# A change to a kernel

A Trainium2 kernel in raw Bass. Each change is traced through the code before it is run; then its result is given, and at the end why.

## The inputs

From the reference program:

~~~python
kernel_name = 'mk_conv_attn_hybrid_d2_conv_nchw256_r4_00a84d'
~~~

The reference program's inputs, by name, type and shape:

~~~text
x: float32 [4, 64, 16, 16]
L0_conv_Wg: float32 [32, 64]
L0_conv_bg: float32 [32]
L0_conv_Wt: float32 [32, 64]
L0_conv_bt: float32 [32]
L0_conv_Wp: float32 [32, 64]
L0_conv_bp: float32 [32]
L0_conv_Wo: float32 [64, 32]
L0_conv_bo: float32 [64]
L1_attn_W_attn: float32 [64, 192]
L1_attn_W_proj: float32 [64, 64]
L1_ffn_Wr: float32 [64, 8]
L1_ffn_br: float32 [8]
L1_ffn_W1: float32 [8, 64, 64]
L1_ffn_b1: float32 [8, 64]
L1_ffn_g1: float32 [8, 64]
L1_ffn_be1: float32 [8, 64]
L1_ffn_m1: float32 [8, 64]
L1_ffn_v1: float32 [8, 64]
L1_ffn_W2: float32 [8, 64, 64]
L1_ffn_b2: float32 [8, 64]
L1_ffn_g2: float32 [8, 64]
L1_ffn_be2: float32 [8, 64]
L1_ffn_m2: float32 [8, 64]
L1_ffn_v2: float32 [8, 64]
L1_ffn_Wo: float32 [8, 64, 64]
L1_ffn_bo: float32 [8, 64]
~~~

## The kernel

This version passes the check below. Parts that the changes do not touch are left out, as marked.

~~~python
from contextlib import ExitStack
import numpy as np
import concourse.bass as bass
from concourse import mybir
F32 = mybir.dt.float32
F32R = mybir.dt.float32r
BF16 = mybir.dt.bfloat16
ALU = mybir.AluOpType
ACT = mybir.ActivationFunctionType
X = mybir.AxisListType.X
P = 128
MASKED = -3.0e38
EPS_LN = 1e-5
EPS_BN = 1e-3
SHAPES = dict(B=4, C=64, CI=32, E=8)
ROWS = {"conv": SHAPES["C"] + 1}
ROLE_THETA, ROLE_PHI, ROLE_Q, ROLE_K = range(4)
PACKS = {
    "conv": (("th4", 256), ("vx", 129), ("g", 65), ("woT", 64)),
    "ident": (("ident", 128), ("roles", 4), ("experts", 8)),
    "attn": (("qk", 256), ("v", 64), ("proj", 64), ("causal", 128), ("bn", 40)),
    "ffn": (("w1", 512), ("w2", 512), ("wo", 256), ("wr", 8), ("br", 8), ("bo", 128)),
}
def columns(pack):
    at, start = {}, 0
    for name, n in PACKS[pack]:
        at[name] = slice(start, start + n)
        start += n
    return at, start
def laid_out(inputs):
    w = {n: np.asarray(inputs[n]) for n in inputs}
    C, CI, E = SHAPES["C"], SHAPES["CI"], SHAPES["E"]
# ... lines 33 to 37 left out
    B, N = w["x"].shape[0], w["x"].shape[2] * w["x"].shape[3]
# ... lines 39 to 45 left out
    e = np.arange(E)
    v["experts"][:] = p[:, None] % E == np.where(e // 2 % 2, e ^ 1, e)
    v = packs["conv"][1]
    for i, n in enumerate("tp"):
# ... lines 50 to 65 left out
    v["proj"][0:C, :] = w["L1_attn_W_proj"]
    v["causal"][:] = np.where(p[None, :] > p[:, None], MASKED, 0.0)
    for i in range(2):
        for j, n in enumerate(("g", "b", "m", "v", "be")):
# ... lines 70 to 88 left out
def conv_attention_moe(nc, a):
    B, C, H, W = a["out"].shape
    N = H * W
    CI, E = SHAPES["CI"], SHAPES["E"]
    NB = N // P
    HEADS, HS = 4, C // 4
    PAIRS = E * C // P
    assert (B, C, N, CI, NB, E, PAIRS) == (4, 64, 256, 32, 2, 8, 4)
    SB = 2
    HW = 2 * HS
    CX = 2 * C + 1
    with ExitStack() as ctx:
        def sb(name, shape, dt=F32):
            return ctx.enter_context(nc.sbuf_tensor(name, shape, dt))
        def ps(name, shape):
            return ctx.enter_context(nc.psum_tensor(name, shape, F32))
        def sem(name):
            return ctx.enter_context(nc.semaphore(name))
# ... lines 107 to 126 left out
        causal_bf = sb("causal_bf", [P, P], BF16)
        ones_r = sb("ones_r", [P, P], F32R)
        ones_f = sb("ones_f", [P, P])
        bn_var = sb("bn_var", [P, 2, PAIRS])
# ... lines 131 to 139 left out
        def per_batch(name, shape, dt=F32):
            return [sb(f"{name}{b}", shape, dt) for b in range(B)]
        def two(name, shape, dt=F32):
            return [sb(f"{name}{i}", shape, dt) for i in range(2)] * (B // 2)
        x1 = sb("x1", [C + 1, B, N])
        f_tmp = per_batch("f_tmp", [P, 2, N], F32R)
        th_s = per_batch("th_s", [P, N], F32R)
        ph_s = per_batch("ph_s", [P, N], F32R)
        vx = per_batch("vx", [P, NB, CX])
        m1 = per_batch("m1", [P, NB])
        diag1 = per_batch("diag1", [P, NB, P], F32R)
        p1 = per_batch("p1", [P, NB, N])
        r1 = per_batch("r1", [P, NB])
        t1 = per_batch("t1", [P, NB, C])
# ... lines 154 to 179 left out
        gwT = sb("gwT", [2 * E, N], F32R)
        cw = sb("cw", [P, N])
        h2 = sb("h2", [P, PAIRS, B * N])
        o_sb = sb("o_sb", [P, B // SB, N])
        A = ps("A", [P, 3, 512])
        PR = [ps(f"PR{i}", [P, 512]) for i in range(2)]
        Q = [ps(f"Q{i}", [P, 512]) for i in range(2)]
        M = ps("M", [P, 512])
        sums = [A[:, 2, 0:N], M[:, N:2 * N]]
        pv1 = [A[:, (b + 1) % 2, 0:NB * (C + 1)].rearrange("p (n c) -> p n c", n=NB) for b in range(B)]
        vps = Q[0][:, 0:NB * C]
        pv2 = M[:, N:2 * N]
        uT = M[:, 0:N]
        yTps = M[0:C, N:2 * N]
        x_in = [sem(f"x_in{i}") for i in range(2)]
        conv_in, ident_in, attn_in, ffn_in, out_done = map(
            sem, ("conv_in", "ident_in", "attn_in", "ffn_in", "out_done"))
        warm_ok = sem("warm_ok")
        filled = sem("filled")
        v_const = sem("v_const")
        vx_w, vxw_ok = sem("vx_w"), sem("vxw_ok")
        bn_step, bn_pow, wr_ok, sel_ok = map(sem, ("bn_step", "bn_pow", "wr_ok", "sel_ok"))
        f_ps, vx_ps, f_rnd, f_split, vx_ok = map(sem, ("f_ps", "vx_ps", "f_rnd", "f_split", "vx_ok"))
        s1_ps, m1_ok, d1_ok, s1t_ps, p1_ok, pv1_ps, r1_ok, t1_ok = map(
            sem, ("s1_ps", "m1_ok", "d1_ok", "s1t_ps", "p1_ok", "pv1_ps", "r1_ok", "t1_ok"))
        for i, l in enumerate(ln):
            for n in ("stats", "aggr", "eps", "pow", "xs", "T", "TT"):
                l["s_" + n] = sem(f"ln{i}_s_{n}")
        q_ps, k_ps, v_ps, q_rnd, k_rnd, k_split, q_ok, k_ok, v_ok = map(
            sem, ("q_ps", "k_ps", "v_ps", "q_rnd", "k_rnd", "k_split", "q_ok", "k_ok", "v_ok"))
        s2a_ps, s2b_ps, m2_ok, d2a_ok, d2b_ok, s2t_ps, p2_ok = map(
            sem, ("s2a_ps", "s2b_ps", "m2_ok", "d2a_ok", "d2b_ok", "s2t_ps", "p2_ok"))
        pv2_ps, u_ok, uT_ps, r2_ok, y2_ok, yT_ps, y_ok, pj_ps, t2_ok = map(
            sem, ("pv2_ps", "u_ok", "uT_ps", "r2_ok", "y2_ok", "yT_ps", "y_ok", "pj_ps", "t2_ok"))
        rows_done = sem("rows_done")
        layer_ps, relu_ok = ([sem(f"{name}{s}") for s in range(3)] for name in ("layer_ps", "relu_ok"))
        aff_ok = [sem(f"aff_ok{s}") for s in range(2)]
        xsum_ok = sem("xsum_ok")
        g_ps, g_step, g_exp, g_ok, gT_ps, gT_ok, wb_ps, cw_ps, cw_ok = map(
            sem, ("g_ps", "g_step", "g_exp", "g_ok", "gT_ps", "gT_ok", "wb_ps", "cw_ps", "cw_ok"))
        gated, l3_ps, o_ok = map(sem, ("gated", "l3_ps", "o_ok"))
        FILL = {"loads": 10, 1: 1, 2: 1}
        CONV_STEPS = 4
        KEYS_ON_PE = 1
        ATTN_SLOT = {4: 4, 5: 5, 5.1: 5, 5.2: 5, 5.3: 5, 5.5: 6, 5.6: 6, 6: 7, 6.1: 7, 6.2: 7, 7: 8, 7.1: 8, 8: 9, 8.1: 9, 8.15: 9, 9.9: 10, 8.2: 9,
                     8.25: 9, 9: 10, 9.1: 10, 10: 11, 10.2: 11}
        FFN_SLOT = {11.0: 13, 11.1: 13, 11.2: 14, 11.3: 15, 12.0: 16, 12.1: 16, 12.2: 16, 12.3: 16, 13.0: 16}
        FFN_PIECES = {11.0: (0, 0, 0), 11.1: (0, 0, 1), 11.2: (0, 0, 2), 11.3: (0, 0, 3),
                      12.0: (0, 1, 0), 12.1: (0, 1, 1), 12.2: (0, 1, 2), 12.3: (0, 1, 3), 13.0: (1, 0, 0)}
        SLOTS = 1 + ATTN_SLOT[10] + 2 * (B - 1)
        def slot_of(step, b):
            if step in FFN_SLOT:
                return FFN_SLOT[step] if b == 0 else None
            if step in (0.9, 1):
                return b + 1 if (b < 2) == (step == 1) else None
            if step in (10, 10.2) and (b == 2) != (step == 10.2):
                return None
            if step in (8.15, 8.25, 9.9) and b < B - 1:
                return None
            if step < CONV_STEPS:
                return int(step) + b
            return ATTN_SLOT[step] + 2 * b
        def schedule(*order):
            for slot in range(SLOTS):
                for step in order:
                    for b in range(B):
                        if slot_of(step, b) == slot:
                            yield step, b
        def diagonal(engine, out, m):
            n = m.shape[1]
            return engine.tensor_tensor(out, neg_ident[:, :].unsqueeze(1).to_broadcast([P, n, P]),
                                        m.unsqueeze(2).to_broadcast([P, n, P]), ALU.mult)
        def own_columns(v2_b, start):
            return v2_b[:, :, :, start:start + HS]
        SETS = [(0, 1), (2,), (3,)]
        SCORE_BANKS = [A[:, i, :] for i in range(2)]
        LAYER_BANKS = {(0, 0): (PR, PR), (0, 1): (SCORE_BANKS, PR), (1, 0): (SCORE_BANKS, PR), (1, 1): (SCORE_BANKS, PR),
                       (2, 0): (Q, PR), (2, 1): (Q, PR)}
        AFFINE = {0: (1, 3), 1: (0, 1), 2: ()}
        def order_of(s, i, q):
            return 2 * PAIRS // 2 * (q // 2) + 2 * i + q % 2 if s == 2 else PAIRS * i + q
        def layer(s, i, q):
            return order_of(s, i, q), LAYER_BANKS[s, i][q // 2][q % 2][:, 0:len(SETS[s]) * N]
        def finished(s, i, q):
            if i and q in AFFINE[s]:
                return aff_ok[s], AFFINE[s].index(q) + 1
            if s == 2:
                return relu_ok[s], order_of(s, i, q) + 1
            return relu_ok[s], PAIRS * i + len([p for p in range(q + 1) if not (i and p in AFFINE[s])])
        def columns_of(s):
            return slice(SETS[s][0] * N, (SETS[s][-1] + 1) * N)
        block = ctx.enter_context(nc.Block())
        @block.sync
        def _(sp):
            sp.dma_start(x1[:, 0, :], a["x1"][:, 0, :]).then_inc(x_in[0], 16)
            sp.dma_start(x1[:, 1:B, :], a["x1"][:, 1:B, :]).then_inc(x_in[1], 16)
            sp.dma_start(packs["attn"][:, :], a["pack_attn"]).then_inc(attn_in, 16)
            sp.dma_start(packs["ffn"][:, :], a["pack_ffn"]).then_inc(ffn_in, 16)
            ov = a["out"].rearrange("(s t) c h w -> s (t c) (h w)", t=SB)
            for s in range(B // SB):
                sp.wait_ge(o_ok, s + 1)
                sp.dma_start(ov[s], o_sb[:, s, :]).then_inc(out_done, 16)
            sp.wait_ge(out_done, 16 * (B // SB))
        @block.gpsimd
        def _(pool):
            pool.memset(ones_f[:, :], 1.0).then_inc(filled, 1)
            pool.memset(half[:, :], -0.5).then_inc(filled, 1)
            for i in range(2):
                pool.memset(own_columns(v2[i], HS), 1.0).then_inc(filled, 1)
            def root(i, b):
                pool.wait_ge(ln[i]["s_eps"], b + 1)
                pool.tensor_tensor(ln[i]["rs"][b][:, :], ln[i]["var"][b][:, :], half[:, 0:NB],
                                   ALU.pow).then_inc(ln[i]["s_pow"], 1)
            for step, b in schedule(9, 6, 10, 10.2, 7, 3, 0.9, 1):
                if step in (0.9, 1):
                    if b == 0:
                        pool.wait_ge(v_const, 2)
                        pool.wait_ge(filled, 2)
                    pool.wait_ge(m1_ok, b + 1)
                    diagonal(pool, diag1[b][:, :, :], m1[b][:, :]).then_inc(d1_ok, 1)
                if step == 3:
                    root(0, b)
                if step == 7 and b == 0:
                    pool.wait_ge(bn_step, 1)
# ... lines 304 to 313 left out
                if step in (10, 10.2) and 0 < b < B - 1:
                    pool.wait_ge(ln[1]["s_TT"], b + 1)
                    if b > 1:
                        pool.wait_ge(xsum_ok, b - 1)
                    first = (x2T[:, 0, :] if b == 1 else xsum[b - 2][:, :])
                    pool.tensor_tensor(xsum[b - 1][:, :], first, x2T[:, b, :],
                                       ALU.add).then_inc(xsum_ok, 1)
        @block.scalar
        def _(act):
            act.dma_start(packs["conv"][:, :], a["pack_conv"]).then_inc(conv_in, 16)
            act.dma_start(packs["ident"][:, :], a["pack_ident"]).then_inc(ident_in, 16)
            def copy(out, in_):
                return act.activation(out, in_, ACT.Copy)
            act.wait_ge(vx_w, 1)
            copy(conv_vx[:, 0:C], Q[1][0:C + 1, 0:C]).then_inc(vxw_ok, 1)
            def relu(s, i, q):
                n, bank = layer(s, i, q)
                out = (h2 if i else h1)[:, q, columns_of(s)]
                act.wait_ge(layer_ps[s], n + 1)
                act.activation(out, bank, ACT.Relu, bias=bn_c[:, i, q:q + 1],
                               scale=bn_s[:, i, q:q + 1]).then_inc(relu_ok[s], 1)
            def xT_copy(i, b, out, bank):
                act.wait_ge(ln[i]["s_T"], b + 1)
                copy(out, bank[:, 0:N]).then_inc(ln[i]["s_TT"], 1)
            for step, b in schedule(8, 10.2, 11.3, 0, 0.1, 2, 5.1, 5.2, 10, 8.2, 5, 11.0, 11.1, 5.6, 7, 11.2, 12.0, 12.2, 4):
                if step == 0:
                    act.wait_ge(f_ps, b + 1)
                    copy(f_tmp[b][:, :, :], Q[b % 2][:, :].rearrange("p (t n) -> p t n", t=2)).then_inc(f_rnd, 1)
                if step == 0.1:
                    act.wait_ge(vx_ps, b + 1)
                    copy(vx[b][:, :, :], PR[0][:, 0:NB * CX].rearrange("p (n c) -> p n c", n=NB)).then_inc(vx_ok, 1)
                if step == 2:
                    act.wait_ge(s1t_ps, b + 1)
                    act.activation(p1[b][:, :, :], Q[(b + 1) % 2][:, :].rearrange("p (n i) -> p n i", n=NB),
                                   ACT.Exp).then_inc(p1_ok, 1)
                if step == 4:
                    xT_copy(0, b, xT[b][:, :], Q[1] if b else PR[1])
                if step == 5:
                    act.wait_ge(v_ps, b + 1)
                    act.wait_ge(filled, 3 + b % 2)
                    if b > 1:
                        act.wait_ge(pv2_ps, b - 1)
                    copy(own_columns(v2[b], 0), vps.rearrange("p (n h d) -> p n h d", n=NB, h=HEADS)).then_inc(v_ok, 1)
                if step == 5.1:
                    if b > 1:
                        act.wait_ge(q_ok, b - 1)
                    act.wait_ge(q_ps, b + 1)
                    copy(qk_tmp[b][:, 0, :], PR[0][:, :]).then_inc(q_rnd, 1)
                if step == 5.2:
                    if b > 1:
                        act.wait_ge(k_ok, b - 1)
                    act.wait_ge(k_ps, b + 1)
                    copy(qk_tmp[b][:, 1, :], PR[1][:, :]).then_inc(k_rnd, 1)
                if step == 5.6 and b < KEYS_ON_PE:
                    act.wait_ge(k_split, b + 1)
                    copy(k_s[b][:, :, :].rearrange("p g n -> p (g n)"), PR[1][:, :]).then_inc(k_ok, 1)
                if step == 7:
                    if b > 1:
# ... lines 372 to 409 left out
        def _(v):
            def mul_add(out, in0, scalar, in1):
                return v.scalar_tensor_tensor(out=out, in0=in0, scalar=scalar, in1=in1, op0=ALU.mult, op1=ALU.add)
            v.memset(warm[:, :], 0.0).then_inc(warm_ok, 1)
            v.memset(ones_r[:, :].bitcast(F32), 1.0).then_inc(v_const, 1)
            v.wait_ge(ident_in, 16)
            v.tensor_scalar(neg_ident[:, :], ident, -1.0, None, ALU.mult).then_inc(v_const, 1)
            v.tensor_copy(ident_bf[:, :], ident).then_inc(v_const, 1)
            v.tensor_scalar(minus_hi[:, :], ident, role[ROLE_K], None, ALU.mult).then_inc(v_const, 1)
            def mask_constant():
                v.wait_ge(attn_in, 16)
                v.tensor_copy(causal_bf[:, :], packs["attn.causal"]).then_inc(v_const, 1)
            def norm_parameters(part):
                g, bb, m, var, be = (bn[:, :, j, :] for j in range(5))
                if part == 0:
                    v.wait_ge(attn_in, 16)
                    v.tensor_scalar(bn_var[:, :, :], var, EPS_BN, None, ALU.add).then_inc(bn_step, 1)
                    v.tensor_tensor(bn_d[:, :, :], bb, m, ALU.subtract).then_inc(bn_step, 1)
                    return
                v.wait_ge(bn_pow, 1)
                v.tensor_tensor(bn_s[:, :, :], g, bn_rs[:, :, :], ALU.mult).then_inc(bn_step, 1)
# ... lines 431 to 434 left out
            def expert_weights():
                v.wait_ge(ffn_in, 16)
                v.tensor_copy(pair_sel[:, :, :], packs["ident.experts"][0:2 * E, :].unsqueeze(2).to_broadcast([2 * E, E, C]))\
                    .then_inc(sel_ok, 1)
                v.tensor_scalar(wr4[:, :], wr, 1.0 / B, None, ALU.mult).then_inc(wr_ok, 1)
            def layer_norm(i, b, t, ready):
                l = ln[i]
                v.wait_ge(ready, b + 1)
                for n in range(NB):
                    v.bn_stats(l["st"][b][:, n, :], t[:, n, :]).then_inc(l["s_stats"], 1)
                for n in range(NB):
                    v.wait_ge(l["s_stats"], NB * b + n + 1)
                    v.bn_aggr(l["mv"][b][:, n, :], l["st"][b][:, n, :]).then_inc(l["s_aggr"], 1)
                v.wait_ge(l["s_aggr"], NB * (b + 1))
                v.tensor_scalar(l["var"][b][:, :], l["mv"][b][:, :, 1], EPS_LN, None, ALU.add).then_inc(l["s_eps"], 1)
            def affine(s, i, q):
                n, bank = layer(s, i, q)
                v.wait_ge(layer_ps[s], n + 1)
                v.wait_ge(bn_step, 5)
                v.tensor_scalar(h2[:, q, columns_of(s)], bank, bn_s[:, i, q:q + 1], bn_c[:, i, q:q + 1], ALU.mult,
                                ALU.add).then_inc(aff_ok[s], 1)
            def normed(i, b, t):
                l = ln[i]
                v.wait_ge(l["s_pow"], b + 1)
                for n in range(NB):
                    v.tensor_scalar(l["xs"][b][:, n, :, :], t[:, n, :].unsqueeze(1).to_broadcast([P, 2, C]),
                                    l["mv"][b][:, n, 0:1], l["rs"][b][:, n:n + 1],
                                    ALU.subtract, ALU.mult).then_inc(l["s_xs"], 1)
            for step, b in schedule(6, 8.1, 6.1, 6.2, 0.9, 1, 3, 0, 5.1, 5.3, 3.1, 9, 12.1, 9.1, 12.3, 8, 7, 2):
                if step == 0:
                    v.wait_ge(f_rnd, b + 1)
                    for i, (out, r) in enumerate(((th_s, ROLE_THETA), (ph_s, ROLE_PHI))):
                        mul_add(out[b][:, :], f_tmp[b][:, i, :].bitcast(F32), role[r],
                                Q[b % 2][:, i * N:(i + 1) * N]).then_inc(f_split, 1)
                if step in (0.9, 1):
                    v.wait_ge(s1_ps, b + 1)
                    v.tensor_reduce(m1[b][:, :], A[:, b % 2, :].rearrange("p (n j) -> p n j", n=NB), X,
                                    ALU.max).then_inc(m1_ok, 1)
                if step == 2 and b == 0:
                    mask_constant()
                    norm_parameters(0)
                if step == 3:
                    v.wait_ge(pv1_ps, b + 1)
                    v.reciprocal(r1[b][:, :], pv1[b][:, :, C]).then_inc(r1_ok, 1)
                    v.wait_ge(r1_ok, b + 1)
                    v.wait_ge(vx_ok, b + 1)
                    for n in range(NB):
                        i = mul_add(t1[b][:, n, :], pv1[b][:, n, 0:C], r1[b][:, n:n + 1], vx[b][:, n, C + 1:CX])
                    i.then_inc(t1_ok, 1)
                    layer_norm(0, b, t1[b], t1_ok)
                if step == 3.1:
                    normed(0, b, t1[b])
                if step == 7 and b == 0:
                    expert_weights()
                if step == 8 and b == 0:
                    norm_parameters(1)
                if step == 5.1:
                    v.wait_ge(q_rnd, b + 1)
                    mul_add(q_s[b][:, :, :].rearrange("p g n -> p (g n)"), qk_tmp[b][:, 0, :].bitcast(F32),
                            role[ROLE_Q], PR[0][:, :]).then_inc(q_ok, 1)
                if step == 5.3 and b >= KEYS_ON_PE:
                    v.wait_ge(k_rnd, b + 1)
                    mul_add(k_s[b][:, :, :].rearrange("p g n -> p (g n)"), qk_tmp[b][:, 1, :].bitcast(F32),
                            role[ROLE_K], PR[1][:, :]).then_inc(k_ok, 1)
                if step == 6:
                    v.wait_ge(s2a_ps, b + 1)
# ... lines 501 to 550 left out
            for s in range(B // SB):
                for q in range(PAIRS):
# ... lines 553 to 557 left out
                    if q in AFFINE[s]:
                        v.scalar_tensor_tensor(out=h, in0=h, scalar=0.0, in1=gate, op0=ALU.max, op1=ALU.mult)\
                            .then_inc(gated, 1)
                    else:
                        v.tensor_tensor(h, h, gate, ALU.mult).then_inc(gated, 1)
            v.wait_ge(cw_ok, 1)
# ... lines 564 to 567 left out
        def _(pe):
            def mm(out, lhsT, rhs, start=True, stop=True, **k):
                return pe.matmul(out, lhsT, rhs, start=start, stop=stop, **k)
            def keep_busy(step, bank):
                for _ in range(FILL[step]):
                    mm(bank, warm[:, 0:P], warm[:, 0:bank.shape[-1]])
            pe.wait_ge(warm_ok, 1)
            keep_busy("loads", M[:, :])
            pe.wait_ge(conv_in, 16)
            mm(Q[1][0:C + 1, 0:C], conv_g, conv_woT).then_inc(vx_w, 1)
            logits = [M[:, n * E:(n + 1) * E] for n in range(NB)]
            def transposed(i, b, bank):
                pe.wait_ge(ln[i]["s_xs"], NB * (b + 1))
                for n in range(NB):
                    last = pe.transpose(bank[:, n * P:(n + 1) * P],
                                        ln[i]["xs"][b][:, n, :, :].rearrange("p t c -> p (t c)"), ident)
                last.then_inc(ln[i]["s_T"], 1)
            def residual(*batches):
                pe.wait_ge(t2_ok, batches[-1] + 1)
                for n in range(NB):
                    for b in batches:
                        side = (b % SB) * C
                        mm(sums[b // SB][side:side + C, n * P:(n + 1) * P], t2[b][:, n, :], ident, start=(n == 0),
                           stop=False)
            def first_layer(s, q):
                n, bank = layer(s, 0, q)
                if s == 0 and q > 1:
                    pe.wait_ge(*finished(0, 0, q - 2))
                elif s == 1:
                    pe.wait_ge(*finished(0, 1, q))
                elif s == 2 and q > 1:
                    pe.wait_ge(*finished(1, 1, q))
                copy = slice((q % 2) * C, (q % 2) * C + C)
                mm(bank, w1[copy, q * P:(q + 1) * P],
                   x2T[copy, :, :].rearrange("p b n -> p (b n)")[:, columns_of(s)]).then_inc(layer_ps[s], 1)
            def second_layer(s, q):
                pe.wait_ge(*finished(s, 0, q + 1))
                if s == 0 and q == 0:
                    pe.wait_ge(p2_ok, 2 * B)
                for pair in (q, q + 1):
                    bank = layer(s, 1, pair)[1]
                    for e in range(2):
                        rows = slice(e * C, e * C + C)
                        to = ((e + pair) % 2) * C
                        last = mm(bank[to:to + C, :], w2[rows, pair, to:to + C], h1[rows, pair, columns_of(s)])
                    last.then_inc(layer_ps[s], 1)
            for step, b in schedule(8, 10.2, 6, 8.1, 8.15, 0.9, 3, 0, 0.1, 1, 2, 2.1, 5.1, 5, 10, 8.2, 8.25, 11.0, 7, 7.1, 5.5, 9,
                                    11.2, 12.0, 12.2, 9.9, 4):
                if step == 0:
                    pe.wait_ge(x_in[min(b, 1)], 16)
                    if b == 1:
                        pe.wait_ge(vxw_ok, 1)
                    if b > 1:
                        pe.wait_ge(f_split, 2 * (b - 1))
                    if b > 2:
                        pe.wait_ge(p1_ok, b - 2)
                    for i in range(2):
                        last = mm(Q[b % 2][:, i * N:(i + 1) * N], conv_th4[:, i, :], x1[:, b, :])
                    last.then_inc(f_ps, 1)
                if step == 0.1:
                    if b == 0:
                        pe.wait_ge(vxw_ok, 1)
                    else:
                        pe.wait_ge(vx_ok, b)
                    for n in range(NB):
                        for t in range(2):
                            last = mm(PR[0][t * C:(t + 1) * C, n * CX:(n + 1) * CX],
                                      x1[:, b, n * P + t * C:n * P + (t + 1) * C], conv_vx)
                    last.then_inc(vx_ps, 1)
                if step in (0.9, 1):
                    if b > 1:
                        pe.wait_ge(m1_ok, b - 1)
                    if b > 2:
                        pe.wait_ge(t1_ok, b - 2)
                    if b == 0:
                        keep_busy(1, A[:, b % 2, :])
                    pe.wait_ge(f_split, 2 * (b + 1))
                    for n in range(NB):
                        last = mm(A[:, b % 2, n * N:(n + 1) * N], th_s[b][:, n * P:(n + 1) * P], ph_s[b][:, :])
                    last.then_inc(s1_ps, 1)
                if step == 2:
                    pe.wait_ge(f_split, 2 * min(b + 2, B))
                    if b == 0:
                        keep_busy(2, Q[(b + 1) % 2][:, :])
                    if b > 1:
                        pe.wait_ge(p1_ok, b - 1)
                    for n in range(NB):
                        mm(Q[(b + 1) % 2][:, n * N:(n + 1) * N], ph_s[b][:, n * P:(n + 1) * P], th_s[b][:, :],
                           start=(n == 0), stop=False)
                if step == 2.1:
                    pe.wait_ge(d1_ok, b + 1)
                    for n in range(NB):
                        last = mm(Q[(b + 1) % 2][:, n * N:(n + 1) * N], ones_r[:, :],
                                  diag1[b][:, :, :].rearrange("p n i -> p (n i)"), start=False, stop=(n == NB - 1))
                    last.then_inc(s1t_ps, 1)
                if step == 3:
                    pe.wait_ge(m1_ok, min(b + 2, B))
                    if b > 2:
                        pe.wait_ge(t1_ok, b - 1)
                    pe.wait_ge(p1_ok, b + 1)
                    pe.wait_ge(vx_ok, b + 1)
                    for i in range(NB):
                        for j in range(NB):
                            for t in range(2):
                                tokens = slice(i * P + t * C, i * P + (t + 1) * C)
                                last = mm(pv1[b][t * C:(t + 1) * C, i, :], p1[b][:, j, tokens], vx[b][:, j, 0:C + 1],
                                          start=(j == 0), stop=(j == NB - 1))
                    last.then_inc(pv1_ps, 1)
                if step == 4:
                    if b == 0:
                        pe.wait_ge(ident_in, 16)
                    else:
                        pe.wait_ge(p1_ok, B - 1)
                        pe.wait_ge(ln[0]["s_TT"], b)
                    transposed(0, b, Q[1] if b else PR[1])
                if step == 5:
                    pe.wait_ge(p1_ok, B)
                    if b > 2:
                        pe.wait_ge(t2_ok, b - 2)
                    for n in range(NB):
                        for t in range(2):
                            last = mm(vps[t * C:(t + 1) * C, n * C:(n + 1) * C],
                                      xT[b][0:C, n * P + t * C:n * P + (t + 1) * C], attn_v)
                    last.then_inc(v_ps, 1)
                if step == 5.1:
                    if b == 0:
                        pe.wait_ge(attn_in, 16)
                        pe.wait_ge(vx_ok, B)
                    else:
                        pe.wait_ge(q_ok, b)
                        pe.wait_ge(k_ok, b)
                    pe.wait_ge(ln[0]["s_TT"], b + 1)
                    for g in range(2):
                        for i in range(2):
                            copy = slice(i * C, i * C + C)
                            last = mm(PR[i][:, g * N:(g + 1) * N], attn_qk[copy, g * P:(g + 1) * P], xT[b][copy, :],
                                      start=(g == 0), stop=(g == 1))
                            if g == 1:
                                last.then_inc((q_ps, k_ps)[i], 1)
                if step == 5.5 and b < KEYS_ON_PE:
                    if b == 0:
                        pe.wait_ge(v_const, 5)
                    pe.wait_ge(k_rnd, b + 1)
                    mm(PR[1][:, :], minus_hi[:, :], qk_tmp[b][:, 1, :], start=False, skip_group_check=True)\
                        .then_inc(k_split, 1)
                def rows(s, h, cols):
                    return s[b][64 * (h % 2):64 * (h % 2) + 64, h // 2, cols]
                def scores(bank, t, g, left, right, left_cols, right_cols, start):
                    return mm(bank[:, g, :], rows(left, 2 * g + t, left_cols), rows(right, 2 * g + t, right_cols),
                              start=start, stop=False)
                def mask(out, left, right, heads, stop):
                    return mm(out, left[:, :], right[:, :].unsqueeze(1).to_broadcast([P, heads, P]), start=False,
                              stop=stop)
                first, second, both = slice(0, P), slice(P, N), slice(0, N)
                if step == 6:
                    if b > 0:
                        pe.wait_ge(p2_ok, 2 * b)
                    else:
                        pe.wait_ge(v_const, 5)
                        pe.wait_ge(t1_ok, B)
                    pe.wait_ge(q_ok, b + 1)
                    pe.wait_ge(k_ok, b + 1)
                    mixed = A[:, 0, :].rearrange("p (g t j) -> p t g j", g=2, t=2)
                    wide = [A[:, 1 + t, :].rearrange("p (g j) -> p g j", g=2) for t in range(2)]
                    scores(mixed[:, 0, :, :], 0, 0, q_s, k_s, first, first, True)
                    scores(wide[1], 1, 0, q_s, k_s, second, both, True)
                    scores(mixed[:, 0, :, :], 0, 1, q_s, k_s, first, first, False).then_inc(rows_done, 1)
                    scores(wide[1], 1, 1, q_s, k_s, second, both, False)
                    scores(wide[0], 0, 0, q_s, k_s, second, both, True)
# ... lines 737 to 760 left out
                if step == 7.1:
                    pe.wait_ge(d2a_ok, b + 1)
                    pe.wait_ge(d2b_ok, b + 1)
                    by_head = diag2[b][:, :, :, :].rearrange("p (g t) n i -> p t g (n i)", t=2)
                    for t in range(2):
                        last = mm(A[:, t, :].rearrange("p (g i) -> p g i", g=2), ones_r[:, :], by_head[:, t, :, :],
                                  start=False)
                        if t == 0:
                            last.then_inc(s2t_ps, 1)
                    mm(A[:, 2, :].rearrange("p (h i) -> p h i", h=HEADS), ones_r[:, :], diag2[b][:, :, 1, :],
                       start=False).then_inc(s2t_ps, 1)
                if step == 8:
                    pe.wait_ge(v_ok, b + 1)
                    if b > 0:
                        pe.wait_ge(y_ok, b)
                    for k, order in ((0, (0, 2, 1, 3)), (1, (0, 1, 2, 3))):
                        for h in order:
                            bank = 2 if k else h % 2
                            if h < 2:
                                pe.wait_ge(p2_ok, 2 * b + 1 + min(bank, 1))
                            weights = p2[b][:, 2, h * P:(h + 1) * P] if k else \
                                p2[b][:, bank, (h // 2) * N:(h // 2 + 1) * N]
                            last = mm(pv2[HW * h:HW * (h + 1), (second if k else both)], v2[b][:, k, h, :], weights,
                                      start=(k == 0), stop=(k == 1))
                    last.then_inc(pv2_ps, 1)
# ... lines 786 to 796 left out
                if step == 9:
                    pe.wait_ge(v_ok, min(b + 3, B))
                    if b > 0:
                        pe.wait_ge(t2_ok, b)
                    pe.wait_ge(y_ok, b + 1)
                    for n in range(NB):
                        for t in range(2):
                            last = mm(Q[0][t * C:(t + 1) * C, n * C:(n + 1) * C],
                                      yT[b][:, n * P + t * C:n * P + (t + 1) * C], attn_proj)
                    last.then_inc(pj_ps, 1)
                if step in (8.15, 8.25):
                    residual(int(step == 8.25))
                if step == 9.9:
                    pe.wait_ge(xsum_ok, B - 2)
                    pe.wait_ge(wr_ok, 1)
                    pe.wait_ge(y_ok, B)
                    for n in range(NB):
                        mm(logits[n], xsum[B - 3][0:C, n * P:(n + 1) * P], wr4[0:C, :], start=(n == 0), stop=False)
                        mm(logits[n], ones_f[0:1, :], br, start=False, stop=False)
                if step in (10, 10.2):
                    pe.wait_ge(p1_ok, B)
                    pe.wait_ge(ln[0]["s_TT"], B)
                    if b > 0:
# ... lines 820 to 823 left out
                if step in FFN_PIECES:
                    s, i, q = FFN_PIECES[step]
                    if i == 0:
# ... lines 827 to 831 left out
                        first_layer(s, q + 1)
                    else:
                        second_layer(s, q)
            def third_layer(s, q):
                pe.wait_ge(gated, PAIRS * s + q + 1)
                for t in range(SB):
                    b = SB * s + t
                    last = mm(sums[s][t * C:t * C + C, :], wo[:, q, :], h2[:, q, b * N:(b + 1) * N], start=False,
                              stop=(q == PAIRS - 1))
                if q == PAIRS - 1:
                    last.then_inc(l3_ps, 1)
# ... lines 843 to 864 left out
            for q in range(PAIRS):
                last = mm(A[:, q // 2, (q % 2) * N:(q % 2 + 1) * N],
                          pair_sel[:, 2 * q:2 * q + 2, :].rearrange("e t c -> e (t c)"), gwT[:, :])
                if q % 2:
                    last.then_inc(wb_ps, 1)
            mm(M[:, 0:N], bo, gwT[:, :].bitcast(F32)).then_inc(cw_ps, 1)
            second_layer(2, 0)
            first_layer(2, 2)
# ... lines 873 to 882 left out
def kernel(**inputs):
# ... lines 884 to 888 left out
    for name, v in laid_out(inputs).items():
        arrays[f"in_{name}_dram"] = v
        args[name] = nc.dram_tensor(f"in_{name}_dram", v.shape, _mybir.dt.from_np(v.dtype), kind="ExternalInput").ap()
    args["out"] = nc.dram_tensor("out_0_dram", inputs["x"].shape, _mybir.dt.float32, kind="ExternalOutput").ap()
# ... lines 893 to 896 left out
~~~

## The check

Each version is built for the chip and then run in the instruction-level simulator with its race detector on. The run must end, and the outputs must be finite and agree with the reference within bounds. A version can fail by a data race, a semaphore race, a deadlock, NaN or inf, wrong values, a read of memory that it has not written, or a refusal by the build. The simulator fills memory that was never written with NaN and refuses most reads of bytes that still belong to an earlier tile. The race detector takes semaphore waits and drains, with what follows from them, as order. Queue order serves between TensorE's matmuls and transposes, except in the row-tile case below; on another engine it does not order a compute instruction's write after an earlier compute instruction's read, whatever the distance. It also counts as data races, when nothing orders them, two engines on one PSUM bank and 32-partition quadrant, reads included; two matmuls from different row tiles of one tiling mode into one bank and quadrant; and two Pool instructions in which different Q7 cores both read or both write the same 16 partitions, the cores being counted from each operand's start partition. A wait on an engine's compute instruction covers its earlier compute instructions. Most reads of SBUF or PSUM bytes last written under another tensor's name are refused, padding included.

## Change 1, to the kernel above

~~~diff
--- before.py
+++ after.py
@@ -1,4 +1,5 @@
 from contextlib import ExitStack
+import itertools
 import numpy as np
 import concourse.bass as bass
 from concourse import mybir
@@ -186,7 +187,8 @@
         Q = [ps(f"Q{i}", [P, 512]) for i in range(2)]
         M = ps("M", [P, 512])
         sums = [A[:, 2, 0:N], M[:, N:2 * N]]
-        pv1 = [A[:, (b + 1) % 2, 0:NB * (C + 1)].rearrange("p (n c) -> p n c", n=NB) for b in range(B)]
+        pv1 = [bank[:, 0:NB * (C + 1)].rearrange("p (n c) -> p n c", n=NB) for bank in (PR[1], M, Q[1], M)]
+        s1t = [(A[:, 2, :], Q[0])[b % 2] for b in range(B)]
         vps = Q[0][:, 0:NB * C]
         pv2 = M[:, N:2 * N]
         uT = M[:, 0:N]
@@ -218,29 +220,28 @@
         g_ps, g_step, g_exp, g_ok, gT_ps, gT_ok, wb_ps, cw_ps, cw_ok = map(
             sem, ("g_ps", "g_step", "g_exp", "g_ok", "gT_ps", "gT_ok", "wb_ps", "cw_ps", "cw_ok"))
         gated, l3_ps, o_ok = map(sem, ("gated", "l3_ps", "o_ok"))
-        FILL = {"loads": 10, 1: 1, 2: 1}
-        CONV_STEPS = 4
+        FILL = {"loads": 10, 1: 1}
+        BATCH_OF = {2.8: 3, 3: 3, 3.05: 3, 3.1: 2, 3.15: 3}
         KEYS_ON_PE = 1
         ATTN_SLOT = {4: 4, 5: 5, 5.1: 5, 5.2: 5, 5.3: 5, 5.5: 6, 5.6: 6, 6: 7, 6.1: 7, 6.2: 7, 7: 8, 7.1: 8, 8: 9, 8.1: 9, 8.15: 9, 9.9: 10, 8.2: 9,
                      8.25: 9, 9: 10, 9.1: 10, 10: 11, 10.2: 11}
         FFN_SLOT = {11.0: 13, 11.1: 13, 11.2: 14, 11.3: 15, 12.0: 16, 12.1: 16, 12.2: 16, 12.3: 16, 13.0: 16}
         FFN_PIECES = {11.0: (0, 0, 0), 11.1: (0, 0, 1), 11.2: (0, 0, 2), 11.3: (0, 0, 3),
                       12.0: (0, 1, 0), 12.1: (0, 1, 1), 12.2: (0, 1, 2), 12.3: (0, 1, 3), 13.0: (1, 0, 0)}
+        FRONT_SLOTS = 7
         SLOTS = 1 + ATTN_SLOT[10] + 2 * (B - 1)
         def slot_of(step, b):
             if step in FFN_SLOT:
                 return FFN_SLOT[step] if b == 0 else None
-            if step in (0.9, 1):
-                return b + 1 if (b < 2) == (step == 1) else None
+            if step in BATCH_OF:
+                return FRONT_SLOTS if b == BATCH_OF[step] else None
             if step in (10, 10.2) and (b == 2) != (step == 10.2):
                 return None
             if step in (8.15, 8.25, 9.9) and b < B - 1:
                 return None
-            if step < CONV_STEPS:
-                return int(step) + b
             return ATTN_SLOT[step] + 2 * b
         def schedule(*order):
-            for slot in range(SLOTS):
+            for slot in range(FRONT_SLOTS, SLOTS):
                 for step in order:
                     for b in range(B):
                         if slot_of(step, b) == slot:
@@ -290,8 +291,9 @@
                 pool.wait_ge(ln[i]["s_eps"], b + 1)
                 pool.tensor_tensor(ln[i]["rs"][b][:, :], ln[i]["var"][b][:, :], half[:, 0:NB],
                                    ALU.pow).then_inc(ln[i]["s_pow"], 1)
-            for step, b in schedule(9, 6, 10, 10.2, 7, 3, 0.9, 1):
-                if step in (0.9, 1):
+            front = ((1, 0), (1, 1), (1, 2), (3, 0), (1, 3), (3, 1), (3, 2))
+            for step, b in itertools.chain(front, schedule(9, 6, 10, 10.2, 7, 3)):
+                if step == 1:
                     if b == 0:
                         pool.wait_ge(v_const, 2)
                         pool.wait_ge(filled, 2)
@@ -335,7 +337,9 @@
             def xT_copy(i, b, out, bank):
                 act.wait_ge(ln[i]["s_T"], b + 1)
                 copy(out, bank[:, 0:N]).then_inc(ln[i]["s_TT"], 1)
-            for step, b in schedule(8, 10.2, 11.3, 0, 0.1, 2, 5.1, 5.2, 10, 8.2, 5, 11.0, 11.1, 5.6, 7, 11.2, 12.0, 12.2, 4):
+            front = ((0, 0), (0.1, 0), (0, 1), (0.1, 1), (0, 2), (0.1, 2), (2, 0), (0, 3), (0.1, 3), (2, 1), (2, 2), (4, 0),
+                     (2, 3), (5.1, 0), (5.2, 0), (4, 1), (5.6, 0), (5, 0))
+            for step, b in itertools.chain(front, schedule(8, 10.2, 11.3, 5.1, 5.2, 10, 8.2, 5, 11.0, 11.1, 7, 11.2, 12.0, 12.2, 4)):
                 if step == 0:
                     act.wait_ge(f_ps, b + 1)
                     copy(f_tmp[b][:, :, :], Q[b % 2][:, :].rearrange("p (t n) -> p t n", t=2)).then_inc(f_rnd, 1)
@@ -344,7 +348,7 @@
                     copy(vx[b][:, :, :], PR[0][:, 0:NB * CX].rearrange("p (n c) -> p n c", n=NB)).then_inc(vx_ok, 1)
                 if step == 2:
                     act.wait_ge(s1t_ps, b + 1)
-                    act.activation(p1[b][:, :, :], Q[(b + 1) % 2][:, :].rearrange("p (n i) -> p n i", n=NB),
+                    act.activation(p1[b][:, :, :], s1t[b].rearrange("p (n i) -> p n i", n=NB),
                                    ACT.Exp).then_inc(p1_ok, 1)
                 if step == 4:
                     xT_copy(0, b, xT[b][:, :], Q[1] if b else PR[1])
@@ -460,13 +464,16 @@
                     v.tensor_scalar(l["xs"][b][:, n, :, :], t[:, n, :].unsqueeze(1).to_broadcast([P, 2, C]),
                                     l["mv"][b][:, n, 0:1], l["rs"][b][:, n:n + 1],
                                     ALU.subtract, ALU.mult).then_inc(l["s_xs"], 1)
-            for step, b in schedule(6, 8.1, 6.1, 6.2, 0.9, 1, 3, 0, 5.1, 5.3, 3.1, 9, 12.1, 9.1, 12.3, 8, 7, 2):
+            front = ((0, 0), (1, 0), (0, 1), (0, 2), (1, 1), (1, 2), (2, 0), (0, 3), (3, 0), (3.05, 0), (1, 3), (3.1, 0),
+                     (3, 1), (3.05, 1), (3, 2), (3.1, 1), (5.1, 0), (3, 3), (3.05, 2))
+            for step, b in itertools.chain(front, schedule(6, 8.1, 6.1, 6.2, 3.1, 5.1, 5.3, 3.05, 3.15, 9, 12.1, 9.1, 12.3, 8,
+                                                           7)):
                 if step == 0:
                     v.wait_ge(f_rnd, b + 1)
                     for i, (out, r) in enumerate(((th_s, ROLE_THETA), (ph_s, ROLE_PHI))):
                         mul_add(out[b][:, :], f_tmp[b][:, i, :].bitcast(F32), role[r],
                                 Q[b % 2][:, i * N:(i + 1) * N]).then_inc(f_split, 1)
-                if step in (0.9, 1):
+                if step == 1:
                     v.wait_ge(s1_ps, b + 1)
                     v.tensor_reduce(m1[b][:, :], A[:, b % 2, :].rearrange("p (n j) -> p n j", n=NB), X,
                                     ALU.max).then_inc(m1_ok, 1)
@@ -481,8 +488,9 @@
                     for n in range(NB):
                         i = mul_add(t1[b][:, n, :], pv1[b][:, n, 0:C], r1[b][:, n:n + 1], vx[b][:, n, C + 1:CX])
                     i.then_inc(t1_ok, 1)
+                if step == 3.05:
                     layer_norm(0, b, t1[b], t1_ok)
-                if step == 3.1:
+                if step in (3.1, 3.15):
                     normed(0, b, t1[b])
                 if step == 7 and b == 0:
                     expert_weights()
@@ -611,16 +619,17 @@
                         to = ((e + pair) % 2) * C
                         last = mm(bank[to:to + C, :], w2[rows, pair, to:to + C], h1[rows, pair, columns_of(s)])
                     last.then_inc(layer_ps[s], 1)
-            for step, b in schedule(8, 10.2, 6, 8.1, 8.15, 0.9, 3, 0, 0.1, 1, 2, 2.1, 5.1, 5, 10, 8.2, 8.25, 11.0, 7, 7.1, 5.5, 9,
-                                    11.2, 12.0, 12.2, 9.9, 4):
+            front = ((0, 0), (0.1, 0), (0, 1), (0.1, 1), (1, 0), (0, 2), (0.1, 2), (2, 0), (1, 1), (2.1, 0), (1, 2), (0, 3),
+                     (0.1, 3), (2, 1), (3, 0), (1, 3), (2.1, 1), (2, 2), (2.1, 2), (3, 1), (2, 3), (3, 2), (4, 0), (2.1, 3),
+                     (5.1, 0), (3, 3), (5, 0), (4, 1), (5.5, 0))
+            for step, b in itertools.chain(front, schedule(8, 10.2, 6, 8.1, 8.15, 5.1, 5, 10, 8.2, 8.25, 11.0, 7, 7.1, 9, 11.2,
+                                                           12.0, 12.2, 9.9, 4)):
                 if step == 0:
                     pe.wait_ge(x_in[min(b, 1)], 16)
                     if b == 1:
                         pe.wait_ge(vxw_ok, 1)
                     if b > 1:
                         pe.wait_ge(f_split, 2 * (b - 1))
-                    if b > 2:
-                        pe.wait_ge(p1_ok, b - 2)
                     for i in range(2):
                         last = mm(Q[b % 2][:, i * N:(i + 1) * N], conv_th4[:, i, :], x1[:, b, :])
                     last.then_inc(f_ps, 1)
@@ -634,11 +643,9 @@
                             last = mm(PR[0][t * C:(t + 1) * C, n * CX:(n + 1) * CX],
                                       x1[:, b, n * P + t * C:n * P + (t + 1) * C], conv_vx)
                     last.then_inc(vx_ps, 1)
-                if step in (0.9, 1):
+                if step == 1:
                     if b > 1:
                         pe.wait_ge(m1_ok, b - 1)
-                    if b > 2:
-                        pe.wait_ge(t1_ok, b - 2)
                     if b == 0:
                         keep_busy(1, A[:, b % 2, :])
                     pe.wait_ge(f_split, 2 * (b + 1))
@@ -646,24 +653,23 @@
                         last = mm(A[:, b % 2, n * N:(n + 1) * N], th_s[b][:, n * P:(n + 1) * P], ph_s[b][:, :])
                     last.then_inc(s1_ps, 1)
                 if step == 2:
-                    pe.wait_ge(f_split, 2 * min(b + 2, B))
-                    if b == 0:
-                        keep_busy(2, Q[(b + 1) % 2][:, :])
+                    pe.wait_ge(f_split, 2 * (b + 1 + b % 2))
                     if b > 1:
                         pe.wait_ge(p1_ok, b - 1)
                     for n in range(NB):
-                        mm(Q[(b + 1) % 2][:, n * N:(n + 1) * N], ph_s[b][:, n * P:(n + 1) * P], th_s[b][:, :],
+                        mm(s1t[b][:, n * N:(n + 1) * N], ph_s[b][:, n * P:(n + 1) * P], th_s[b][:, :],
                            start=(n == 0), stop=False)
                 if step == 2.1:
                     pe.wait_ge(d1_ok, b + 1)
                     for n in range(NB):
-                        last = mm(Q[(b + 1) % 2][:, n * N:(n + 1) * N], ones_r[:, :],
+                        last = mm(s1t[b][:, n * N:(n + 1) * N], ones_r[:, :],
                                   diag1[b][:, :, :].rearrange("p n i -> p (n i)"), start=False, stop=(n == NB - 1))
                     last.then_inc(s1t_ps, 1)
                 if step == 3:
-                    pe.wait_ge(m1_ok, min(b + 2, B))
-                    if b > 2:
-                        pe.wait_ge(t1_ok, b - 1)
+                    if b == 2:
+                        pe.wait_ge(f_split, 2 * B)
+                    if b == 3:
+                        pe.wait_ge(t1_ok, 2)
                     pe.wait_ge(p1_ok, b + 1)
                     pe.wait_ge(vx_ok, b + 1)
                     for i in range(NB):
@@ -677,7 +683,7 @@
                     if b == 0:
                         pe.wait_ge(ident_in, 16)
                     else:
-                        pe.wait_ge(p1_ok, B - 1)
+                        pe.wait_ge(t1_ok, B - 1)
                         pe.wait_ge(ln[0]["s_TT"], b)
                     transposed(0, b, Q[1] if b else PR[1])
                 if step == 5:
@@ -724,7 +730,8 @@
                         pe.wait_ge(p2_ok, 2 * b)
                     else:
                         pe.wait_ge(v_const, 5)
-                        pe.wait_ge(t1_ok, B)
+                        pe.wait_ge(m1_ok, B)
+                        pe.wait_ge(p1_ok, B - 1)
                     pe.wait_ge(q_ok, b + 1)
                     pe.wait_ge(k_ok, b + 1)
                     mixed = A[:, 0, :].rearrange("p (g t j) -> p t g j", g=2, t=2)
@@ -770,6 +777,8 @@
                     mm(A[:, 2, :].rearrange("p (h i) -> p h i", h=HEADS), ones_r[:, :], diag2[b][:, :, 1, :],
                        start=False).then_inc(s2t_ps, 1)
                 if step == 8:
+                    if b == 0:
+                        pe.wait_ge(t1_ok, B)
                     pe.wait_ge(v_ok, b + 1)
                     if b > 0:
                         pe.wait_ge(y_ok, b)
~~~

### Trace

1. Diff, hunk by hunk.
 - Imports: `itertools`.
 - PSUM names: `pv1` moves from banks A1/A0 to `PR[1], M, Q[1], M`. New `s1t` is A2 for b=0 and 2, Q[0] for b=1 and 3.
 - Tables: `FILL` loses key 2, `CONV_STEPS` goes, and `BATCH_OF` and `FRONT_SLOTS = 7` are added. `schedule` now starts at slot 7.
 - Pool: explicit `front` for steps 1 and 3.
 - ACT: explicit `front`; step 2 reads `s1t[b]`.
 - DVE: explicit `front`; `layer_norm` becomes step 3.05, and `normed` runs at 3.1 and 3.15.
 - PE: explicit `front`. Waits change in steps 0 (`p1_ok` removed), 1 (`t1_ok` removed), 2 (`f_split` threshold), 3, 4, 6 and 8.

2. Does any work vanish because `schedule` starts at slot 7? Attention entries below slot 7 are 4 for b=0 (slot 4) and b=1 (slot 6), 5/5.1/5.2/5.3 for b=0 (slot 5), and 5.5/5.6 for b=0 (slot 6). PE's front holds (4,0), (5.1,0), (5,0), (4,1), (5.5,0). ACT's holds (4,0), (5.1,0), (5.2,0), (4,1), (5.6,0), (5,0). DVE's holds (5.1,0), and its 5.3 does nothing for b=0 under `b >= KEYS_ON_PE`. Nothing is lost.

3. Normalization, all four batches. `layer_norm` is at (3.05, 0..2) in front, and b=3 through `BATCH_OF` in slot 7. `normed` is at (3.1,0) and (3.1,1) in front, b=2 through 3.1 and b=3 through 3.15 in slot 7. Pool roots 0, 1, 2 are in front and 3 is in slot 7. Each runs once, in batch order.

4. PE front, first trips.
 - (0,0) writes Q0, `f_ps`=1. (0.1,0) writes PR0.
 - (0,1) writes Q1 after `vxw_ok`, so ACT's read of the woT product is over.
 - (0.1,1) waits `vx_ok` 1.
 - (1,0) waits `f_split` 2 and writes A0.
 - (0,2) waits `f_split` 2. The batch 0 `mul_add`s on Q0 are then done, and they followed `f_rnd` 1, so ACT's read is done too.
 - (2,0) has threshold 2*(0+1+0)=2 and writes A2, which nothing has touched.
 - (1,1) waits `f_split` 4 and writes A1.

 Every one of these is reachable: DVE's (0,0), (1,0), (0,1) feed them.

5. (2.1,0) waits `d1_ok` 1. Pool (1,0) needs `m1_ok` 1, from DVE (1,0), which needs `s1_ps` 1. That is met. A2 gets start=True on n=0 only, which clears the whole bank's bits on all quadrants. n=1 then overwrites and the diagonal adds. This agrees with the zero-region rule in the Trainium skill's "PSUM — Partial Sum Buffer". `s1t_ps`=1, and ACT (2,0) gives `p1_ok`=1.

6. Is the removed `p1_ok` wait in step 0 needed? It guarded Q1 while batch 0's transposed scores lived there. (0,3) now follows no score use of Q1, and `pe.wait_ge(f_split, 2 * (b - 1))` = 4 covers batch 1's readers. The removal is sound. The removed `t1_ok` in step 1 guarded `pv1` in A0/A1. `pv1` is no longer in A, and `m1_ok` b-1 covers the reduce.

7. PE middle.
 - (1,2): `m1_ok` 1, `f_split` 6. DVE (0,2) comes before (1,1), so 6 is reachable.
 - (0,3): f_ps=4. ACT (0,3) follows ACT (2,0), already met, so `f_rnd`=4.
 - (0.1,3): `vx_ok` 3.
 - (2,1): threshold 2*(1+1+1)=6. Q0 last held batch 2, whose reads end at `f_split` 6, so the bank is free.
 - (3,0): `p1_ok` 1, `vx_ok` 1, writes PR1, unused before.
 - (1,3): `m1_ok` 2, `f_split` 8. DVE (0,3) precedes (3,0), so 8 is reached.
 - (2.1,1): `d1_ok` 2.
 - (2,2): threshold 2*(2+1+0)=6, plus `p1_ok` 1, so ACT has left A2.
 - (2.1,2): `d1_ok` 3, from `m1_ok` 3 at DVE (1,2).
 - (3,1): `p1_ok` 2, writes M, which only PE has written so far.

 All of these pass.

8. PE (2,3). The line is `pe.wait_ge(f_split, 2 * (b + 1 + b % 2))`. For b=3, b % 2 = 1, so the threshold is 2*(3+1+1) = 10. The old line was `2 * min(b + 2, B)`, capped at 8. How many increments exist?

9. Counting `f_split`. The only printed increment is in DVE step 0: `.then_inc(f_split, 1)` inside a two-entry loop over theta and phi. DVE's front has (0,0), (0,1), (0,2), (0,3) once each, and step 0 is absent from its `schedule(...)`. The total is 2*4 = 8. The semaphore is cleared nowhere and no other printed line raises it. The printed PE step 3 for b=2 waits for `2 * B` = 8, the full total. Parts of the kernel body are left out, but those around DVE step 0 are printed. The threshold 10 is above all that is produced.

10. What depends on it? PE takes its instructions in program order, so (3,2), (4,0), (2.1,3) and the rest never issue. DVE reaches (3,2) and waits `pv1_ps` 3, where only 2 came. ACT passes (2,2) and then waits at (4,0) for `ln[0]["s_T"]` 1. Pool finishes (3,1) and waits at (3,2) for `s_eps` 3. SP waits for `o_ok` 1. Every engine is blocked and nobody left can raise `f_split`.

11. Might a race come before the hang?
 - PE's M write in (3,1) comes after only its own `keep_busy` and is read by DVE after `pv1_ps` 2.
 - PR1 from (3,0) is read by DVE after `pv1_ps` 1.
 - Q0 in (2,1) is read by ACT after `s1t_ps` 2.
 - A2 is handed from ACT to PE by `p1_ok` 1.
 - A0/A1 are handed back by `m1_ok` 1 and 2.
 - Pool (3,0) waits `s_eps` 1, which DVE produces at (3.05,0), before DVE (1,3), so no cycle forms there. `t1_ok` precedes it in DVE (3,0).

 No two engines meet on one bank before the stall.

12. Remaining places, briefly.
 - (4,0) rewrites PR1 after `s_xs` 2, which follows batch 0's `t1`.
 - (3,3) reuses M after `t1_ok` 2.
 - (4,1) writes Q1 after `t1_ok` 3, which covers `pv1[2]`.
 - Step 6 for b=0 has `m1_ok` 4 and `p1_ok` 3, covering A0, A1 and A2.
 - Step 8 for b=0 has `t1_ok` 4 for M.

 These would hold, but are never reached beyond (2,3). Operands stay legal: ACT and DVE read PSUM, and Pool's operands are SBUF.

13. Weighing: one fault is certain on every schedule, the wait for `f_split` ≥ 10 with 8 increments. No earlier race, uninitialised read or build refusal was found. The forecast is a hang at PE step 2, batch 3.

Verdict before the run: it deadlocks (chance of passing: 3 in 100).

### Result

The version deadlocked.

~~~text
DeadlockException: Deadlock detected!
simulate(): machine quiescent with 18 timeline(s) still parked — deadlock:
  core 0 I-139: parked on SemWait { wait: SyncWait { sync_type: semaphore, id: 134, ant_name: Some("ln0_s_T"), wait_mode: sem_ge_imm, wait_value: Some(1), wait_reg: None }, receive_overhead_ns: 8 }
  core 0 I-347: parked on SemWait { wait: SyncWait { sync_type: semaphore, id: 126, ant_name: Some("pv1_ps"), wait_mode: sem_ge_imm, wait_value: Some(3), wait_reg: None }, receive_overhead_ns: 7 }
  core 0 I-57: parked on SemWait { wait: SyncWait { sync_type: semaphore, id: 189, ant_name: Some("o_ok"), wait_mode: sem_ge_imm, wait_value: Some(1), wait_reg: None }, receive_overhead_ns: 0 }
  core 0 I-670: parked on SemWait { wait: SyncWait { sync_type: semaphore, id: 119, ant_name: Some("f_split"), wait_mode: sem_ge_imm, wait_value: Some(10), wait_reg: None }, receive_overhead_ns: 12 }
  core 0 I-82: parked on SemWait { wait: SyncWait { sync_type: semaphore, id: 131, ant_name: Some("ln0_s_eps"), wait_mode: sem_ge_imm, wait_value: Some(3), wait_reg: None }, receive_overhead_ns: 35 }
[cut]
~~~

## Trying a fix

Trace steps 8 and 9 found it: I-670 parks on f_split for 10, against 8 increments. A repair must cap batch 3 at 2 * B. Separately, front puts ACT's (5, 0) after (4, 1), so PE's (5, 1) needs v_ok 1 before rewriting Q[0].

~~~diff
--- before.py
+++ after.py
@@ -654,5 +654,5 @@
                     last.then_inc(s1_ps, 1)
                 if step == 2:
-                    pe.wait_ge(f_split, 2 * (b + 1 + b % 2))
+                    pe.wait_ge(f_split, 2 * min(b + 1 + b % 2, B))
                     if b > 1:
                         pe.wait_ge(p1_ok, b - 1)
@@ -689,4 +689,6 @@
                 if step == 5:
                     pe.wait_ge(p1_ok, B)
+                    if b == 1:
+                        pe.wait_ge(v_ok, 1)
                     if b > 2:
                         pe.wait_ge(t2_ok, b - 2)
~~~

Batch 3 now waits for 8, which DVE reaches at (0, 3); `p1_ok` 2 frees Q[0]. Batches 0 to 2 keep thresholds 2, 6 and 6. The added `v_ok` wait orders ACT's read of Q[0] before the next product; ACT reaches it from `v_ps` 1 and `k_split` 1, both issued earlier, so no cycle forms. The risk left is a hidden fault in slots 7 and later, where some lines are left out. Chance of passing: 87 in 100.

The patched version passed the check.

The run confirms that both hunks together end without a deadlock or a reported race; the patched version was not run on a chip. The cap cures the hang and gives up no part of the new order. No run tested the `v_ok` wait alone, so its need is not proven: the tries state it outright, yet part of PE's code between its (5, 0) and (5, 1) is left out. The old `p1_ok` wait stays beside it.

## Why change 1 failed

The rule comes from the code: a wait must not ask for more than all the increments of its semaphore. The earlier line `2 * min(b + 2, B)` was protected by its cap of 8. A chip would hang too, since by the code nothing raises the semaphore to 10.

For `Q[0]` the rule is that a rewrite must follow the last read. Before the change, ACT's (5, 0) preceded its (4, 1), so `s_TT` 2 likely covered that read.

The trace in hindsight. The forecast was right. Steps 8 and 9 decided it, and step 10's list of parked waits matches the message.

There is an omission, though. Step 2 lists (5,0) and (5.6,0) in ACT's front without comparing their order with the old one, and step 12 skips PE step 5. The likely `vps` hazard between ACT (5,0) and PE (5,1) went unseen; it lies past the stall, and the patched version adds a `v_ok` wait there. Part of PE's code between those two is left out. The first result settles that no fault was reported before the hang. The patched version's pass bears out the later places in step 12 as far as the check goes, but does not show whether the hazard would have been reported without the added wait.

To carry over. When a capped wait threshold is rewritten as a formula, evaluate it for every batch, the last included, and compare it with the semaphore's total of increments. When a queue's steps are reordered by hand, recheck each wait that covered an earlier instruction only through the old order.
